# A change to a kernel

A Trainium2 kernel in raw Bass. Each change is traced through the code before it is run; then its result is given, and at the end why.

## The inputs

The reference program's inputs, by name, type and shape:

~~~text
x: float32 [64, 32, 256]
ctx_512: float32 [64, 257, 64]
L0_xattn_Wq: float32 [256, 256]
L0_xattn_Wkv_expand: float32 [512, 64]
L0_xattn_Wout: float32 [256, 256]
L0_attn_g_norm: float32 [256]
L0_attn_Wq: float32 [256, 2048]
L0_attn_Wkv: float32 [256, 256]
L0_attn_Wout: float32 [2048, 256]
L0_attn_g_out: float32 [256]
L0_ffn_Wr: float32 [16, 256]
L0_ffn_br: float32 [16]
L0_ffn_W1: float32 [1024, 256]
L0_ffn_W2: float32 [256, 1024]
L1_xattn_Wq: float32 [2048, 256]
L1_xattn_w_kc_q: float32 [16, 128, 192]
L1_xattn_w_kc_kv: float32 [16, 128, 64]
L1_xattn_W_qr: float32 [16, 192, 64]
L1_xattn_W_kr: float32 [16, 64, 64]
L1_xattn_Wo: float32 [256, 2048]
L1_attn_Wq: float32 [16, 256, 16]
L1_attn_bq: float32 [16, 16]
L1_attn_Wk: float32 [4, 256, 16]
L1_attn_bk: float32 [4, 16]
L1_attn_Wv: float32 [4, 256, 16]
L1_attn_bv: float32 [4, 16]
L1_ffn_router_w: float32 [256, 8]
L1_ffn_gate_w: float32 [8, 256, 512]
L1_ffn_up_w: float32 [8, 256, 512]
L1_ffn_down_w: float32 [8, 512, 256]
~~~

## The kernel

This version passes the check below. Parts that the changes do not touch are left out, as marked.

~~~python
# ... lines 1 to 6 stand in the diff
U32 = mybir.dt.uint32
ALU = mybir.AluOpType
ACT = mybir.ActivationFunctionType
X_AXIS = mybir.AxisListType.X
P = 128
BATCH, SEQ, DIM = 64, 32, 256
KEYS, CTX = 257, 64
TOKENS = BATCH * SEQ
TILES = TOKENS // P
TB = P // SEQ
KC = DIM // P
HEADS = 16
HD = DIM // HEADS
GROUPS = 4
PER = HEADS // GROUPS
# ... lines 22 to 27 left out
C_QMASK = 128
# ... lines 29 to 36 left out
C_SEL = 608
# ... lines 38 to 45 left out
class Link:
    def __init__(self, engine, semaphore, per):
        self.engine, self.semaphore, self.per = engine, semaphore, per
# ... lines 49 to 57 left out
def run_steps(engine, step, first, last, full_from, full_to, unroll=2, tiles=TILES):
    def alone(i):
        step(i, i % 2, lambda d: 0 <= i + d < tiles)
    for i in range(first, full_from):
        alone(i)
    count = (full_to - full_from + 1) // unroll * unroll
    with engine.Fori(full_from, full_from + count - unroll + 1, unroll) as r:
        for k in range(unroll):
            step(r + k if k else r, (full_from + k) % 2, lambda d: True)
    for i in range(full_from + count, last + 1):
        alone(i)
def row(tensor, t):
    return tensor[:, bass.ds(t, 1), :].rearrange("p a n -> p (a n)")
class Moments:
    LAST_LINKS = 12
    MANY_LINKS = 14
    def __init__(self, nc, sb, consts):
        self.nc, self.consts = nc, consts
        self.stats = sb("row_stats", [P, TILES, 6])
        self.carrier = sb("carrier", [P, 1])
        self.moments = sb("moments", [P, TILES, 2])
        self.work = sb("moments_work", [P, 8 * TILES])
        self.factors = self.work[:, 7 * TILES:8 * TILES]
# ... lines 81 to 84 left out
    def roots(self, engine, semaphore, eps, scale=1.0, tiles=range(TILES), x=None, fresh=None):
# ... lines 86 to 118 left out
class RowNorm:
    LINKS = 12
    def __init__(self, nc, sb, name, consts, eps):
        self.nc = nc
        self.eps = consts[:, C_LN + eps:C_LN + eps + 1]
        self.stats = sb(name + "_stats", [P, 6])
        self.carrier = sb(name + "_carrier", [P, 1])
        self.moments = sb(name + "_moments", [P, 2])
        self.work = sb(name + "_work", [P, 8])
        self.root = Root(nc, self.work)
# ... lines 129 to 136 left out
class Root:
    LINKS = 9
    MAGIC = 0x5F3759DF
    def __init__(self, nc, work, n=1, columns=None):
        columns = range(n) if columns is None else columns
        self.nc, self.n = nc, len(columns)
        self.links = self.LINKS if self.n == 1 else self.LINKS + 3
        self.v, self.guess, self.y0, self.a, self.y1, self.y2, self.b, self.y3 = (
            work[:, k * n + columns.start:k * n + columns.stop] for k in range(8))
# ... lines 146 to 163 left out
def wait_count(engine, semaphore, count):
    if not isinstance(count, int) or count > 0:
        engine.wait_ge(semaphore, count)
def small_attention(nc, name, scope, moments, x_sb, consts, ident, ident16, causal16, made, loaded, cross, w,
                    ctx32=None, beside=None, front=None):
    sb, pb, sem = scope(name)
# ... lines 170 to 174 left out
    xnT = [sb(f"xnT{u}", [P, KC, P]) for u in range(2)]
# ... lines 176 to 181 left out
    v_stage = [nc.dram_tensor(f"{name}_v_stage{u}", (P, own, block_w), F32, kind="Internal").ap() for u in range(2)]
# ... lines 183 to 190 left out
    ps_T, ps_q, ps_pT, ps_o = pb("ps_T"), pb("ps_q"), pb("ps_pT"), pb("ps_o")
# ... lines 192 to 197 left out
    blank, xn_ready, turned, xnT_ready = sem("blank"), sem("xn_ready"), sem("turned"), sem("xnT_ready")
# ... lines 199 to 204 left out
    o_turned, oT_ready, out_made, x_ready = (sem(n) for n in ("o_turned", "oT_ready", "out_made", "x_ready"))
    stats_taken = sem("stats_taken")
    dve_roots, dve_rest, dve_next, taken, dve_s1, dve_s2 = (sem(n) for n in ("dve_roots", "dve_rest", "dve_next", "taken", "dve_s1", "dve_s2"))
    with nc.Block() as block:
        @block.sync
        def _(sp):
            if cross:
                front.sync(sp)
            sp.wait_ge(blank, 4)
            for t in range(TILES):
                u = t % 2
                sp.wait_ge(v_ready, t + 1)
                wait_count(sp, v_in[u], 64 * (t // 2))
                sp.dma_start(v_stage[u], v_rows[u][:, :, :, :].rearrange("p r g d -> p r (g d)")).then_inc(v_staged, 16)
                sp.wait_ge(v_staged, 16 * t + 16)
                wait_count(sp, o_made, t - 1)
                for r in range(PER):
                    sp.dma_start(v_blocks[u][SEQ * r:SEQ * r + SEQ, :, r, :, :].rearrange("k b g d -> k b (g d)"),
                                 v_stage[u][:, r % own, :].rearrange("(b k) n -> k b n", b=TB)).then_inc(v_in[u], 16)
        @block.gpsimd
        def _(pool):
            def normalise(t):
                if t == TILES - 1:
                    pool.wait_ge(dve_roots, Moments.LAST_LINKS)
                wait_count(pool, turned, t)
                nc.gpsimd.tensor_scalar(xn[:, :], x_sb[:, t, :], moments.moments[:, t, 0:1], moments.factors[:, t:t + 1],
                                        ALU.subtract, ALU.mult).then_inc(xn_ready, 1)
# ... lines 232 to 254 left out
        def _(pe):
            for s, n in made:
                pe.wait_ge(s, n)
            def keep_busy(products):
                for n in range(products):
                    nc.tensor.matmul(ps_o[:, 0:DIM], ident, consts[:, 0:DIM], start=True, stop=True)
# ... lines 261 to 263 left out
            def turn(t):
                pe.wait_ge(xn_ready, t + 1)
                if not cross:
                    wait_count(pe, q1_ready, t)
                for c in range(KC):
                    last = nc.tensor.transpose(ps_T[:, c * P:(c + 1) * P], xn[:, c * P:(c + 1) * P], ident)
                last.then_inc(turned, 1)
# ... lines 271 to 297 left out
            def scores(t):
# ... lines 299 to 308 left out
                for m in range(KC):
                    for b in range(TB):
                        for p in range(2):
                            half = slice(64 * p, 64 * p + 64)
                            rows = slice(b * SEQ, (b + 1) * SEQ)
# ... lines 314 to 349 left out
            def step(i, u, live):
# ... lines 351 to 379 left out
        def _(act):
# ... lines 381 to 383 left out
            def turned_out(t, u):
                act.wait_ge(turned, t + 1)
                last = nc.scalar.copy(xnT[u][:, :, :], ps_T[:, 0:DIM].rearrange("p (c t) -> p c t", c=KC))
                if cross:
                    last = nc.scalar.copy(ctxT[u][:, :], row(ctx32, t))
                last.then_inc(xnT_ready, 1)
# ... lines 390 to 407 left out
            def outs_out(t):
                act.wait_ge(o_turned, t + 1)
                nc.scalar.copy(oT[:, :, :], ps_oT.rearrange("p (c t) -> p c t", c=KC)).then_inc(oT_ready, 1)
# ... lines 411 to 413 left out
            if cross:
                act.wait_ge(front.got_ctx[0], 32)
# ... lines 416 to 425 left out
            def step(i, u, live):
                if cross and isinstance(i, int) and i == 1:
                    act.wait_ge(front.got_ctx[1], 32)
# ... lines 429 to 444 left out
        def _(dve):
            s1, s2 = Link(dve, dve_s1, 1), Link(dve, dve_s2, 1)
            if cross:
                front.statistics(dve, 0)
                dve.wait_ge(front.stats_taken, 1)
# ... lines 450 to 458 left out
            def queries_out(t):
                dve.wait_ge(q_made, t + 1)
                mask = consts[:, C_QMASK:C_QMASK + PER]
# ... lines 462 to 470 left out
            def values_out(t, u):
                dve.wait_ge(kv_made, t + 1)
                wait_count(dve, v_staged, 16 * (t - 1))
                nc.vector.tensor_tensor(v_rows[u][:, 0, :, 0:HD], ps_v[0].rearrange("p (g d) -> p g d", g=GROUPS),
                                        w["bv"][:, :].rearrange("p (g d) -> p g d", g=GROUPS), ALU.add).then_inc(v_ready, 1)
            def outs_ready(t):
# ... lines 477 to 480 left out
                wait_count(dve, o_turned if cross else x_ready, t)
                nc.vector.tensor_tensor(outs[:, :, :], o_view[:, :, 0:HD], inverse[:, :].unsqueeze(2).to_broadcast([P, HEADS, HD]),
                                        ALU.mult).then_inc(o_ready, 1)
            def residual(t):
                if cross:
                    dve.wait_ge(out_made, t + 1)
                    nc.vector.tensor_tensor(row(x_sb, t), row(x_sb, t), ps_out, ALU.add).then_inc(x_ready, 1)
                dve.wait_ge(x_ready, t + 1)
# ... lines 489 to 507 left out
            def normalise(t):
                wait_count(dve, turned, t)
                moments.apply(t, row(x_sb, t), xn[:, :]).then_inc(xn_ready, 1)
            def step(i, u, live):
# ... lines 512 to 518 left out
                if live(2) and cross:
                    normalise(i + 2)
                    if isinstance(i, int) and i == -2:
                        front.casts()
                    elif isinstance(i, int) and i < 2:
                        front.statistics(dve, i + 2)
# ... lines 525 to 529 left out
                    softmax_rest(i)
                if live(1):
                    if cross:
                        queries_out(i + 1)
                    else:
# ... lines 535 to 542 stand in the diff
                if not cross and isinstance(i, int) and i == TILES:
                    dve.wait_ge(xn_ready, TILES)
                    dve.wait_ge(taken, 2)
# ... lines 546 to 555 stand in the diff
        self.made16, self.stats_taken = sem("made16"), sem("stats_taken")
    def sync(self, sp):
        d = self.d
        x = d["x"].rearrange("(c p) n -> p c n", p=P)
        ctx = d["ctx32"].rearrange("c (t k) -> c t k", t=TILES)
        halves = (slice(0, CTX), slice(CTX, 2 * CTX))
# ... lines 562 to 566 left out
        sp.dma_start(self.a_q[:, :, :], d["a_wq"].rearrange("(c p) n -> p c n", p=P)).then_inc(self.got_a, 16)
        for half in halves:
            sp.dma_start(self.a_kv[half, 0, :], d["a_wkv"]).then_inc(self.got_a, 16)
        for half in halves:
            sp.dma_start(self.ctx32[half, 0:X_PART, :], ctx[:, 0:X_PART, :]).then_inc(self.got_ctx[0], 16)
# ... lines 572 to 574 left out
        sp.dma_start(self.a_o[:, :, :], d["a_wo"].rearrange("(c p) n -> p c n", p=P)).then_inc(self.got_late, 16)
        for half in halves:
            sp.dma_start(self.ctx32[half, X_PART:TILES, :], ctx[:, X_PART:TILES, :]).then_inc(self.got_ctx[1], 16)
        sp.dma_start(self.consts[:, C_LOWER:C_ALL], d["consts"][:, C_LOWER:C_ALL]).then_inc(self.got_tables, 16)
    def statistics(self, dve, n):
        dve.wait_ge(self.got_x[n], 16)
        for t in range(n * X_PART, (n + 1) * X_PART):
            last = self.moments.take(t, self.x_sb[:, t, :])
        last.then_inc(self.stats_taken, 1)
    def casts(self):
        v = self.nc.vector
# ... lines 586 to 594 stand in the diff
    xnT = [sb(f"xnT{u}", [P, KC, P]) for u in range(2)]
    qT = sb("qT", [P, TB, GROUPS, PER * SEQ])
    qT_squared = sb("qT_squared", [P, TB, GROUPS, PER * SEQ])
    ones = sb("ones", [P, SEQ])
    k_squared = sb("k_squared", [P, DH])
# ... lines 600 to 621 left out
    ps_q = [pb("ps_q0"), pb("ps_q1")]
    ps_o = [pb(f"ps_o{b}") for b in range(TB)]
    ps_scores, ps_norms, ps_T = ps_o[0:3]
    ps_out, ps_kv = pb("ps_out"), pb("ps_kv")
# ... lines 626 to 628 left out
    names = ("xn_ready turned xnT_ready ones_ready k_made v_made k_sum_ready v_ready k_normed k_turned kT_ready q_made q_ready "
             "squares_ready scores_made scores_out scaled_ready exps_ready probs_ready o_made oT_ready out_made x_ready "
             "dve_roots dve_next taken dve_begun dve_chain dve_tail dve_out").split()
    s = {n: sem(n) for n in names}
    with nc.Block() as block:
        @block.tensor
        def _(pe):
            for semaphore, n in loaded:
                pe.wait_ge(semaphore, n)
            def queries(t, u, g):
                if g == 0:
                    pe.wait_ge(s["xnT_ready"], t + 1)
# ... lines 641 to 647 left out
            def turn(t):
                pe.wait_ge(s["xn_ready"], t + 1)
                for c in range(KC):
                    last = nc.tensor.transpose(ps_T[:, c * P:(c + 1) * P], xn[:, c * P:(c + 1) * P], ident)
                last.then_inc(s["turned"], 1)
# ... lines 653 to 667 left out
            def scores(t):
                pe.wait_ge(s["kT_ready"], t + 1)
                pe.wait_ge(s["q_ready"], 4 * t + 4)
                for b in range(TB):
                    rows = slice(b * SEQ, (b + 1) * SEQ)
# ... lines 673 to 675 left out
                for b in range(TB):
                    rows = slice(b * SEQ, (b + 1) * SEQ)
# ... lines 678 to 680 left out
            def weigh(t, u):
                pe.wait_ge(s["probs_ready"], t + 1)
                for b in range(TB):
                    rows = slice(SEQ * b, SEQ * (b + 1))
                    nc.tensor.matmul(ps_o[b][:, :], v[u][rows, :], probsT[rows, :], start=True, stop=True).then_inc(s["o_made"], 1)
            def finish(t, heads=range(HEADS)):
                if heads[0] == 0:
                    wait_count(pe, s["x_ready"], of_tile(t, t, t - 1))
# ... lines 689 to 693 left out
                if heads[-1] == HEADS - 1:
                    last.then_inc(s["out_made"], 1)
            def keep_busy(products, bank=ps_out):
                for n in range(products):
                    nc.tensor.matmul(bank[:, :], ident, consts[:, 0:512], start=True, stop=True)
            keep_busy(1)
            pe.wait_ge(s["ones_ready"], 1)
            def step(i, u, live):
# ... lines 702 to 710 left out
                if live(2):
                    pe.wait_ge(s["xnT_ready"], i + 3)
# ... lines 713 to 734 left out
        def _(act):
# ... lines 736 to 744 left out
            def turned_out(t, u):
                act.wait_ge(s["turned"], t + 1)
                nc.scalar.copy(xnT[u][:, :, :], ps_T[:, 0:DIM].rearrange("p (c t) -> p c t", c=KC)).then_inc(s["xnT_ready"], 1)
# ... lines 748 to 754 left out
            def outputs_out(t, b):
                act.wait_ge(s["o_made"], 4 * t + b + 1)
                nc.scalar.copy(of_tile(t, oT, oT_last)[:, :, b, :], ps_o[b][:, :].rearrange("p (h q) -> p h q", h=HEADS)).then_inc(s["oT_ready"], 1)
# ... lines 758 to 760 left out
            def step(i, u, live):
# ... lines 762 to 790 left out
        def _(dve):
# ... lines 792 to 798 left out
            for semaphore, n in loaded:
                dve.wait_ge(semaphore, n)
            def normalise(t):
                wait_count(dve, s["turned"], t)
                moments.apply(t, row(x_sb, t), xn[:, :]).then_inc(s["xn_ready"], 1)
            def out_statistics(t):
                dve.wait_ge(s["out_made"], t + 1)
# ... lines 806 to 845 left out
            def residual(t):
# ... lines 847 to 849 left out
                nc.vector.scalar_tensor_tensor(out=row(x_sb, t), in0=out_scaled[:, :], scalar=root.y3[:, of_out:of_out + 1],
                                               in1=row(x_sb, t), op0=ALU.mult, op1=ALU.add).then_inc(s["x_ready"], 1)
                out_link.end()
                dve.wait_ge(s["x_ready"], t + 1)
# ... lines 854 to 857 left out
            def step(i, u, live):
                if live(2):
                    normalise(i + 2)
# ... lines 861 to 873 left out
                    softmax_tail(i)
                if isinstance(i, int) and i == -1:
                    moments.roots(dve, s["dve_roots"], EPS_LN2, 1.0 + LN_EPS, LAST_TWO, x_sb)
                if isinstance(i, int) and i == TILES - 1:
                    dve.wait_ge(s["xn_ready"], TILES)
# ... lines 879 to 908 stand in the diff
                pe.wait_ge(semaphore, n)
            def turn(t):
                pe.wait_ge(s["xn_ready"], t + 1)
# ... lines 912 to 996 stand in the diff
                wait_count(dve, s["turned"], t)
                moments.apply(t, row(x_sb, t), xn[:, :]).then_inc(s["xn_ready"], 1)
            def choose(t):
                square = [P, blocks, blocks]
                dve.wait_ge(s["logits_made"], t + 1)
                router.tile(t)
                router(nc.vector.tensor_tensor(logits[:, :], ps_router[:, 0:blocks], br[:, :], ALU.add))
                own, other = logits[:, :].unsqueeze(2).to_broadcast(square), logits[:, :].unsqueeze(1).to_broadcast(square)
                nc.vector.tensor_tensor(above[:, :, :], other, own, ALU.is_gt)
                router(nc.vector.tensor_tensor(level[:, :, :], other, own, ALU.is_ge))
                router(nc.vector.tensor_tensor(tied[:, :, :], level[:, :, :],
# ... lines 1008 to 1019 stand in the diff
                nc.vector.tensor_tensor(row(x_sb, t), row(x_sb, t), ps_out[:, 0:DIM], ALU.add).then_inc(s["x_ready"], 1)
# ... lines 1021 to 1037 stand in the diff
def fold_weights(nc, name, scope, moments, consts, ident, loaded, raw, a_w, b_w, lastT, last_roped, early, tables_d, ctx_d):
    sb, pb, sem = scope(name)
    half, pairs, fours = HEADS // 2, HEADS // 2, HEADS // 4
    r1 = [sb(f"r1_{g}", [QC, 2, half * DC]) for g in range(2)]
    r2T = [sb(f"r2T_{g}", [P, fours, HK]) for g in range(2)]
    r2 = [sb(f"r2_{g}", [HK, half * DC]) for g in range(2)]
    aT = [sb(f"aT_{k}", [P, 2, DIM]) for k in range(fours)]
    last_cos = sb("last_cos", [BATCH, CTX])
    last_sin = sb("last_sin", [BATCH, CTX])
    last_twice = sb("last_twice", [BATCH, 2, CTX])
    ps = [pb(f"ps{n}") for n in range(8)]
# ... lines 1049 to 1053 left out
    s = {n: sem(n) for n in names}
    with nc.Block() as block:
        @block.gpsimd
        def _(pool):
            for semaphore, n in loaded:
                pool.wait_ge(semaphore, n)
            low, high = slice(0, CTX // 2), slice(CTX // 2, CTX)
            kv = raw["last"]
            cos = consts[0:BATCH, C_LASTCOS:C_LASTCOS + CTX]
            sin = consts[0:BATCH, C_LASTSIN:C_LASTSIN + CTX]
# ... lines 1064 to 1073 left out
        def _(sp):
            early.load_tables(sp, tables_d)
            for t in range(2):
                early.load_keys(sp, ctx_d, t, t)
            sp.wait_ge(s["last_ready"], 2)
            sp.dma_start(last_roped, last_twice[:, 0, :]).then_inc(s["stored"], 16)
            sp.wait_ge(s["stored"], 16)
        @block.tensor
        def _(pe):
            mm = nc.tensor.matmul
            for semaphore, n in loaded:
# ... lines 1085 to 1157 left out
        def _(dve):
# ... lines 1159 to 1176 left out
        def _(act):
# ... lines 1178 to 1198 left out
class RopedKeys:
    SLOTS = CTX // 8
    def __init__(self, nc, sem, wide, narrow):
        self.nc = nc
        wide = wide.rearrange("p c n -> p (c n)")
        narrow = narrow.rearrange("p c n -> p (c n)")
        row = self.SLOTS * CTX
        self.cos, self.sin = wide[:, 0:row], wide[:, row:2 * row]
        self.kv_raw = [wide[:, 2 * row:3 * row], wide[:, 3 * row:4 * row]]
        self.kv_cos, self.kv_sin = (narrow[:, n * row:(n + 1) * row].rearrange("p (j d) -> p j d", d=CTX) for n in range(2))
        self.kv_twice = narrow[:, 2 * row:4 * row].rearrange("p (j n d) -> p j n d", n=2, d=CTX)
        self.s = {n: sem(n) for n in "raw_in0 raw_in1 tables_in pool_products twice_ready".split()}
# ... lines 1211 to 1221 left out
    def multiply(self, pool, t, u, products_free):
# ... lines 1223 to 1226 left out
        half = self.SLOTS // 2
        raw, cos, sin = (tile.rearrange("p (j d) -> p j d", d=CTX) for tile in (self.kv_raw[u], self.cos, self.sin))
# ... lines 1229 to 1241 left out
def latent_attention(nc, name, scope, moments, x_sb, consts, ident, early, ctx_d, last_roped, a_w, b_w, lastT, background=None):
    sb, pb, sem = scope(name)
# ... lines 1244 to 1248 left out
    xnT = sb("xnT", [P, KC, P])
# ... lines 1250 to 1267 left out
    inverse_d = nc.dram_tensor(f"{name}_inverse_rows", (TB, 2, DIM), F32, kind="Internal").ap()
# ... lines 1269 to 1279 left out
    with nc.Block() as block:
        @block.sync
        def _(sp):
            def raw(t, u):
# ... lines 1284 to 1297 left out
            def step(t, u, live):
# ... lines 1299 to 1310 left out
        def _(pool):
# ... lines 1312 to 1315 left out
            half = early.SLOTS // 2
# ... lines 1317 to 1334 left out
            def step(t, u, live):
# ... lines 1336 to 1341 left out
        def _(pe):
            def turn(t):
                pe.wait_ge(s["xn_ready"], t + 1)
                for c in range(KC):
                    last = nc.tensor.transpose(ps_turn[:, c * P:(c + 1) * P], xn[:, c * P:(c + 1) * P], ident)
                last.then_inc(s["turned"], 1)
# ... lines 1348 to 1367 left out
            def last_key(t, u):
                if isinstance(t, int) and t == 0:
                    pe.wait_ge(s["blank"], 4)
                for b in range(TB):
                    for odd in range(2):
                        rows = slice(64 * odd, 64 * odd + 64)
# ... lines 1374 to 1380 left out
            def scores(t, u, g):
                for n in range(2):
                    for b in range(TB):
                        for odd in range(2):
                            rows = slice(64 * odd, 64 * odd + 64)
# ... lines 1386 to 1389 left out
            def weigh_slots(u, first):
                for j in range(first, first + 4):
                    for b in range(TB):
                        for odd in range(2):
                            rows = slice(SEQ * b, SEQ * b + SEQ)
# ... lines 1395 to 1397 left out
            def weigh_tail(u):
                for b in range(TB):
                    for odd in range(2):
                        rows = slice(SEQ * b, SEQ * b + SEQ)
# ... lines 1402 to 1404 left out
            def keep_busy(products):
                for n in range(products):
                    nc.tensor.matmul(ps_turn[:, :], ident, consts[:, 0:512], start=True, stop=True)
# ... lines 1408 to 1421 left out
            def step(t, u, live):
# ... lines 1423 to 1491 left out
            def turned_out(t):
                act.wait_ge(s["turned"], t + 1)
                nc.scalar.copy(xnT[:, :, :], ps_turn[:, 0:DIM].rearrange("p (c t) -> p c t", c=KC)).then_inc(s["xnT_ready"], 1)
# ... lines 1495 to 1529 left out
            def normalise(t):
                wait_count(dve, s["turned"], t)
                moments.apply(t, row(x_sb, t), xn[:, :]).then_inc(s["xn_ready"], 1)
# ... lines 1533 to 1629 left out
SLOTS = TILES + EXPERTS - 1
# ... lines 1631 to 1633 left out
def attention_and_experts(nc, name, scope, moments, x_sb, consts, ident, ident16, causal16, loaded, w, router_w, spare, room,
                          gate_w, up_w, down_w, load_pool, got_gates, got_f, out):
    sb, pb, sem = scope(name)
# ... lines 1637 to 1641 left out
    xnT = [sb(f"xnT{u}", [P, KC, P]) for u in range(2)]
# ... lines 1643 to 1648 left out
    v_stage = [nc.dram_tensor(f"{name}_v_stage{u}", (P, GROUPS * vd), F32, kind="Internal").ap() for u in range(2)]
# ... lines 1650 to 1685 left out
    ps_T, ps_q, ps_pT, ps_o = pb("ps_T"), pb("ps_q"), pb("ps_pT"), pb("ps_o")
# ... lines 1687 to 1692 left out
    ps_x, ps_h, ps_y = ps_T, ps_pT, ps_o
# ... lines 1694 to 1703 left out
    def rows(t, first=0, last=DIM):
# ... lines 1705 to 1714 left out
    with nc.Block() as block:
# ... lines 1716 to 1743 left out
            def normalise(t):
                if t == TILES - 1:
                    pool.wait_ge(s["dve_roots"], Moments.LAST_LINKS)
                wait_count(pool, s["turned"], t)
                g.tensor_scalar(xn[:, :], x_sb[:, t, :], moments.moments[:, t, 0:1], moments.factors[:, t:t + 1],
                                ALU.subtract, ALU.mult).then_inc(s["xn_ready"], 1)
# ... lines 1750 to 1812 left out
        def _(pe):
            mm = nc.tensor.matmul
            def keep_busy(products, bank):
                for n in range(products):
                    mm(bank, ident, consts[:, 0:512], start=True, stop=True)
# ... lines 1818 to 1820 left out
            def turn(t):
                pe.wait_ge(s["xn_ready"], t + 1)
                wait_count(pe, s["q1_ready"], t)
                for c in range(KC):
                    last = nc.tensor.transpose(ps_T[:, c * P:(c + 1) * P], xn[:, c * P:(c + 1) * P], ident)
                last.then_inc(s["turned"], 1)
# ... lines 1827 to 1841 left out
            def scores(t):
# ... lines 1843 to 1849 left out
                for m in range(KC):
                    for b in range(TB):
                        for p in range(2):
                            half = slice(64 * p, 64 * p + 64)
# ... lines 1854 to 1886 left out
            def route(t):
                pe.wait_ge(s["rowT_ready"], t + 1)
                if t == 0:
                    pe.wait_ge(s["centred"], 1)
                for c in range(KC):
                    last = mm(ps_logits[:, t * EXPERTS:(t + 1) * EXPERTS], rowT[t % 2][:, c, :], centred_w[:, c, :],
                              start=(c == 0), stop=(c == KC - 1))
                last.then_inc(s["logits_made"], 1)
            def step(i, u, live):
# ... lines 1896 to 1968 left out
            def down(j, expert):
                pe.wait_ge(s["hT_ready"], j + 1)
                wait_count(pe, s["y_ready"], j)
                for f in range(fc):
                    last = mm(ps_y[:, 0:DIM], hT[:, f, :], down_w[:, bass.ds(expert, 1), f, :].rearrange("p a n -> p (a n)"),
                              start=(f == 0), stop=(f == fc - 1))
                last.then_inc(s["y_made"], 1)
# ... lines 1976 to 1990 left out
        def _(act):
            nc.scalar.activation(tried[:, :], ident[:, 0:1], ACT.Exp)
            def turned_out(t, u):
                act.wait_ge(s["turned"], t + 1)
                nc.scalar.copy(xnT[u][:, :, :], ps_T[:, 0:DIM].rearrange("p (c t) -> p c t", c=KC)).then_inc(s["xnT_ready"], 1)
# ... lines 1996 to 2022 left out
            def step(i, u, live):
# ... lines 2024 to 2066 left out
        def _(dve):
# ... lines 2068 to 2116 left out
            def step(i, u, live):
# ... lines 2118 to 2135 left out
                if isinstance(i, int) and i == len(EARLY) + 2:
                    dve.wait_ge(s["o_ready"], len(EARLY) + 1)
                    dve.wait_ge(s["xn_ready"], len(EARLY))
                    moments.aggregate(EARLY).then_inc(s["early_stats"], 1)
                if isinstance(i, int) and i == TILES - 1:
                    dve.wait_ge(s["xn_ready"], TILES)
# ... lines 2142 to 2146 left out
            v.tensor_tensor(x_sb[:, TILES - 1, :], x_sb[:, TILES - 1, :], outs[:, :, :].rearrange("p h d -> p (h d)"), ALU.add)\
             .then_inc(s["x_ready"], 1)
# ... lines 2149 to 2155 left out
            dve.wait_ge(s["logits_made"], TILES)
# ... lines 2157 to 2204 left out
            v.tensor_scalar(slot_expert[:, :], slot_sum[:, :], float(EXPERTS - 1), None, ALU.min).then_inc(s["experts_ready"], 1)
# ... lines 2206 to 2209 left out
            v.tensor_scalar(token[:, :], token_sum[:, :], float(TOKENS), None, ALU.add).then_inc(s["token_ready"], 1)
            def slot_step(j, u, live):
# ... lines 2212 to 2214 left out
                if live(-1):
                    dve.wait_ge(s["h_turned"], j)
                    v.tensor_copy(hT[:, :, :], ps_h[:, :].rearrange("p (f t) -> p f t", f=fc)).then_inc(s["hT_ready"], 1)
# ... lines 2218 to 2221 left out
            run_steps(dve, slot_step, 0, SLOTS, 1, SLOTS - 1, 2, SLOTS)
def program(nc, d, out):
# ... lines 2224 to 2229 left out
    with outer:
        def scope(name, stack=outer):
            def sb(n, shape, dt=F32):
                return stack.enter_context(nc.sbuf_tensor(f"{name}_{n}", shape, dt))
            def pb(n, width=512, dt=F32):
                return stack.enter_context(nc.psum_tensor(f"{name}_{n}", [P, width], dt))
            def sem(n):
                semaphore = nc.alloc_semaphore(f"{name}_{n}")
# ... lines 2238 to 2240 left out
            return sb, pb, sem
        sb, pb, sem = scope("all")
        x_sb = sb("x", [P, TILES, DIM])
        consts = sb("consts", [P, C_ALL])
        ident16 = sb("ident16", [P, P], BF16)
        causal16 = sb("causal16", [P, HEADS * SEQ // 2], BF16)
        ident = consts[:, C_IDENT:C_IDENT + P]
        moments = Moments(nc, sb, consts)
        c_r = sb("c_r", [P, KC, 16])
# ... lines 2250 to 2256 stand in the diff
        lastT = sb("lastT", [P, BATCH + SEQ])
        last_roped = nc.dram_tensor("last_roped", (BATCH, CTX), F32, kind="Internal").ap()
        got_d = sem("got_d")
        e_q = sb("e_q", [P, KC, DIM])
        e_k = sb("e_k", [P, KC, DIM])
        e_v = sb("e_v", [P, KC, GROUPS * HD])
        e_bias = {n: sb(f"e_{n}", [P, KC]) for n in ("bq", "bk")}
        e_bias["bv"] = sb("e_bv", [P, GROUPS * HD])
        bv_row = nc.dram_tensor("bv_row", (1, GROUPS * HD), F32, kind="Internal").ap()
        bv_laid = sem("bv_laid")
        f_r = sb("f_r", [P, KC, EXPERTS])
        got_e = sem("got_e")
        got_gates, got_f = sem("got_gates"), sem("got_f")
        era1 = outer.enter_context(ExitStack())
        sb1, _, _ = scope("w", era1)
        a_q = sb1("a_q", [P, KC, DIM])
        a_kv = sb1("a_kv", [P, 1, 2 * DIM])
        a_o = sb1("a_o", [P, KC, DIM])
        ctx32 = sb1("ctx32", [P, TILES, P])
        b_q = sb1("b_q", [P, KC, HEADS * DH])
        b_kv = sb1("b_kv", [P, KC, 2 * DH])
        b_o = sb1("b_o", [P, HEADS, DIM])
        b_g = sb1("b_g", [P, KC])
        b_gout = sb1("b_gout", [P, DIM])
# ... lines 2281 to 2287 stand in the diff
            pool.dma_start(b_g[:, :], d["b_g"]).then_inc(got_bq, 16)
            pool.dma_start(b_kv[:, :, :], chunks(d["b_wkv"])).then_inc(got_bq, 16)
            for c in range(KC):
                pool.dma_start(b_q[:, c, :], d["b_wq"][c * P:(c + 1) * P, :]).then_inc(got_bq, 16)
            pool.wait_ge(got_bq, 64)
            pool.dma_start(b_o[:, :, :], chunks(d["b_wo"])).then_inc(got_b, 16)
            pool.dma_start(b_gout[:, :], d["b_gout"].partition_broadcast(P)).then_inc(got_b, 16)
            pool.dma_start(c_r[:, :, :], chunks(d["c_wr"])).then_inc(got_c, 16)
            pool.dma_start(c_br[:, :], d["c_br"].partition_broadcast(P)).then_inc(got_c, 16)
# ... lines 2297 to 2301 left out
            pool.dma_start(c_1[:, :, :], chunks(d["c_w1"])).then_inc(got_c, 16)
            pool.dma_start(c_2[:, :, :], chunks(d["c_w2"])).then_inc(got_c, 16)
        phase = ExitStack()
        with phase:
            small_attention(nc, "xattn0", lambda n: scope(n, phase), moments, x_sb, consts, ident, ident16[:, :], causal16[:, :],
                            [(front.got_first, 16)], [(front.got_a, 48)], True,
                            {"q": a_q, "k": a_kv[:, :, 0:DIM], "v": a_kv[:, :, DIM:2 * DIM], "o": a_o}, ctx32, load_and_scale, front)
        phase = ExitStack()
        with phase:
            shared_key_attention(nc, "attn0", lambda n: scope(n, phase), moments, x_sb, consts, ident, [(got_b, 32), (b_scaled, KC * (1 + HEADS * DH // SCALED))],
# ... lines 2312 to 2314 left out
        sb2, _, _ = scope("raw", era2)
        raw = {
            "q": sb2("q", [P, HEADS, DIM]),
            "cq": sb2("cq", [QC, 2, HEADS, HK]),
            "qr": sb2("qr", [DR, HEADS, DCQ]),
            "kr": sb2("kr", [DR, HEADS, DC]),
            "ckv": sb2("ckv", [HK, HEADS, DC]),
# ... lines 2322 to 2348 stand in the diff
            fold_weights(nc, "fold", lambda n: scope(n, phase), moments, consts, ident, [(got_d, 7 * 16)], raw,
                         d_a, d_b, lastT, last_roped, keys_early, d["consts"], d["ctx"])
        release_semaphores()
        era2.close()
        era3 = outer.enter_context(ExitStack())
        sb3, _, _ = scope("moe", era3)
        f_gate = sb3("gate", [P, EXPERTS, KC, INNER])
        def load_gates(sp):
            for e in range(EXPERTS):
                sp.dma_start(f_gate[:, e, :, :], chunks(d["f_gate"][e])).then_inc(got_gates, 16)
        def load_ups_and_downs(pool):
            for dst, src in ((f_up, d["f_up"]), (f_down, d["f_down"])):
                for e in range(EXPERTS):
                    pool.dma_start(dst[:, e, :, :], chunks(src[e])).then_inc(got_f, 16)
                    yield
        phase = ExitStack()
        with phase:
            latent_attention(nc, "xattn1", lambda n: scope(n, phase), moments, x_sb, consts, ident, keys_early, d["ctx"], last_roped,
                             d_a, d_b, lastT, load_gates)
        f_up = sb3("up", [P, EXPERTS, KC, INNER])
        f_down = sb3("down", [P, EXPERTS, INNER // P, DIM])
        phase = ExitStack()
        with phase:
            attention_and_experts(nc, "attn1", lambda n: scope(n, phase), moments, x_sb, consts, ident, ident16[:, :], causal16[:, :],
                                  [(got_e, 7 * 16)], {"q": e_q, "k": e_k, "v": e_v, **e_bias}, f_r,
                                  [wide[:, :, :].rearrange("p c n -> p (c n)") for wide in (c_1, c_2, d_a)], d_b[:, :, :].rearrange("p c n -> p (c n)"),
                                  f_gate, f_up, f_down, load_ups_and_downs, got_gates, got_f, out)
def _tables(np):
# ... lines 2377 to 2379 left out
    t[:, C_QMASK:C_QMASK + PER] = ((p // HD % PER)[:, None] == np.arange(PER)) * HD ** -0.5
# ... lines 2381 to 2400 left out
def kernel(**inputs):
# ... lines 2402 to 2406 left out
    ctx = a["ctx_512"]
# ... lines 2408 to 2451 left out
~~~

## The check

Each version is built for the chip and then run in the instruction-level simulator with its race detector on. The run must end, and the outputs must be finite and agree with the reference within bounds. A version can fail by a data race, a semaphore race, a deadlock, NaN or inf, wrong values, a read of memory that it has not written, or a refusal by the build. The simulator fills memory that was never written with NaN and refuses most reads of bytes that still belong to an earlier tile.

## Change 1, to the kernel above

~~~diff
--- before.py
+++ after.py
@@ -1,6 +1,7 @@
 import concourse.bass as bass
 from concourse import mybir
 from contextlib import ExitStack
+import itertools
 F32 = mybir.dt.float32
 BF16 = mybir.dt.bfloat16
 I32 = mybir.dt.int32
@@ -535,8 +536,6 @@
                         values_out(i + 1, 1 - u)
                 if live(-2) and not (cross and isinstance(i, int) and i == TILES):
                     residual(i - 2)
-                if cross and isinstance(i, int) and i == TILES + 1:
-                    front.selector(dve)
                 if cross and isinstance(i, int) and i == 1:
                     dve.wait_ge(front.stats_taken, 4)
                     moments.roots(dve, dve_rest, EPS_LN, 1.0, range(X_PART, TILES))
@@ -546,10 +545,10 @@
                     moments.roots(dve, dve_next, EPS_LN, 1.0, ALL_BUT_LAST)
             run_steps(dve, step, -2, TILES + 1, 2, TILES - 3)
 class Front:
-    def __init__(self, nc, sem, d, moments, x_sb, consts, a_q, a_kv, a_o, ctx32, sel16, ident16, causal16):
+    def __init__(self, nc, sem, d, moments, x_sb, consts, a_q, a_kv, a_o, ctx32, ident16, causal16):
         self.nc, self.d, self.moments, self.x_sb, self.consts = nc, d, moments, x_sb, consts
         self.a_q, self.a_kv, self.a_o, self.ctx32 = a_q, a_kv, a_o, ctx32
-        self.sel16, self.ident16, self.causal16 = sel16, ident16, causal16
+        self.ident16, self.causal16 = ident16, causal16
         self.got_first, self.got_a, self.got_late, self.got_tables = (sem(n) for n in ("got_first", "got_a", "got_late", "got_tables"))
         self.got_x = [sem(f"got_x{n}") for n in range(TILES // X_PART)]
         self.got_ctx = [sem(f"got_ctx{n}") for n in range(2)]
@@ -586,9 +585,6 @@
         v.tensor_copy(self.ident16[:, :], self.consts[:, C_IDENT:C_IDENT + P]).then_inc(self.made16, 1)
         v.tensor_copy(self.causal16[:, :].rearrange("p (h k) -> p h k", h=HEADS // 2),
                       self.consts[:, C_CAUSAL:C_CAUSAL + SEQ].unsqueeze(1).to_broadcast([P, HEADS // 2, SEQ])).then_inc(self.made16, 1)
-    def selector(self, dve):
-        dve.wait_ge(self.got_tables, 16)
-        self.nc.vector.tensor_copy(self.sel16[:, :], self.consts[0:16, C_SEL:C_SEL + 1024]).then_inc(self.made16, 1)
 def shared_key_attention(nc, name, scope, moments, x_sb, consts, ident, loaded, wq, wkv, wo, g_out):
     sb, pb, sem = scope(name)
     xn = sb("xn", [P, DIM])
@@ -879,30 +875,46 @@
                     dve.wait_ge(s["taken"], 1)
                     moments.roots(dve, s["dve_next"], EPS_LN, 1.0, ALL_BUT_TWO)
             run_steps(dve, step, -2, TILES + 1, 2, TILES - 3)
-def block_routed_ffn(nc, name, scope, moments, x_sb, consts, ident, loaded, wr, br, w1, w2, sel16, background=None):
+def block_routed_ffn(nc, name, scope, moments, x_sb, consts, ident, loaded, wr, br, w1, w2, background=None):
     sb, pb, sem = scope(name)
     blocks, top_k, chunks = 16, 4, 8
     xn = sb("xn", [P, DIM])
-    xnT = sb("xnT", [P, KC, P])
+    xnT = [sb(f"xnT{u}", [P, KC, P]) for u in range(2)]
     logits = sb("logits", [P, blocks])
     above = sb("above", [P, blocks, blocks])
     level = sb("level", [P, blocks, blocks])
     tied = sb("tied", [P, blocks, blocks])
     beaten = sb("beaten", [P, blocks, blocks])
     rank = sb("rank", [P, blocks])
-    mask = sb("mask", [P, blocks])
-    maskT = sb("maskT", [blocks, P], BF16)
+    mask, maskT = sb("mask", [P, SEQ]), sb("maskT", [P, SEQ])
+    mask_rows = [nc.dram_tensor(f"{name}_mask_rows{u}", (blocks, P), F32, kind="Internal").ap() for u in range(2)]
+    spread = [sb(f"spread{u}", [P, chunks, P]) for u in range(2)]
     hidden = [sb(f"hidden{u}", [P, chunks, P]) for u in range(2)]
     masked = [sb(f"masked{u}", [P, chunks, P]) for u in range(2)]
     ps_T, ps_router, ps_out = pb("ps_T"), pb("ps_router"), pb("ps_out")
     ps_h = [pb("ps_h0"), pb("ps_h1")]
-    ps_mask = pb("ps_mask", 1024)
-    names = ("xn_ready turned xnT_ready logits_made mask_ready mask_turned maskT_ready h_made h_ready spread masked_ready "
+    names = ("xn_ready turned xnT_ready logits_made mask_ready maskT_ready mask_out spread0 spread1 h_made h_ready masked_ready "
              "out_made x_ready dve_roots dve_router").split()
     s = {n: sem(n) for n in names}
     with nc.Block() as block:
-        if background:
-            block.sync(background)
+        @block.gpsimd
+        def _(pool):
+            for t, _ in zip(itertools.count(), background(pool)):
+                if t < TILES:
+                    pool.wait_ge(s["xn_ready"], t + 1)
+        @block.sync
+        def _(sp):
+            for t in range(TILES):
+                u = t % 2
+                sp.wait_ge(s["maskT_ready"], t + 1)
+                wait_count(sp, s[f"spread{u}"], 32 * (t // 2))
+                for b in range(TB):
+                    sp.dma_start(mask_rows[u][:, b * SEQ:(b + 1) * SEQ], maskT[b * SEQ:b * SEQ + blocks, :]).then_inc(s["mask_out"], 16)
+                sp.wait_ge(s["mask_out"], 64 * t + 64)
+                wait_count(sp, s["masked_ready"], t - 1)
+                rows = mask_rows[u].rearrange("(f h) n -> h f n", h=2)
+                for h in range(2):
+                    sp.dma_start(spread[u][64 * h:64 * h + 64, :, :], rows[h].partition_broadcast(64)).then_inc(s[f"spread{u}"], 16)
         @block.tensor
         def _(pe):
             for semaphore, n in loaded:
@@ -912,85 +924,64 @@
                 for c in range(KC):
                     last = nc.tensor.transpose(ps_T[:, c * P:(c + 1) * P], xn[:, c * P:(c + 1) * P], ident)
                 last.then_inc(s["turned"], 1)
-            def route(t):
+            def route(t, u):
                 pe.wait_ge(s["xnT_ready"], t + 1)
+                wait_count(pe, s["mask_ready"], t)
                 for c in range(KC):
-                    last = nc.tensor.matmul(ps_router[:, 0:blocks], xnT[:, c, :], wr[:, c, :], start=(c == 0), stop=(c == KC - 1))
+                    last = nc.tensor.matmul(ps_router[:, 0:blocks], xnT[u][:, c, :], wr[:, c, :], start=(c == 0), stop=(c == KC - 1))
                 last.then_inc(s["logits_made"], 1)
-            def turn_mask(t):
-                pe.wait_ge(s["mask_ready"], t + 1)
-                nc.tensor.transpose(ps_router[0:blocks, P:2 * P], mask[:, :], ident).then_inc(s["mask_turned"], 1)
-            def up(t):
+            def up(t, u):
                 for half in range(2):
                     wait_count(pe, s["h_ready"], 2 * t + half - 1)
                     for j in range(chunks // 2):
                         f = half * chunks // 2 + j
                         for c in range(KC):
-                            last = nc.tensor.matmul(ps_h[half][:, j * P:(j + 1) * P], w1[:, c, f * P:(f + 1) * P], xnT[:, c, :],
+                            last = nc.tensor.matmul(ps_h[half][:, j * P:(j + 1) * P], w1[:, c, f * P:(f + 1) * P], xnT[u][:, c, :],
                                                     start=(c == 0), stop=(c == KC - 1))
                     last.then_inc(s["h_made"], 1)
-            def spread(t):
-                pe.wait_ge(s["maskT_ready"], t + 1)
-                wait_count(pe, s["masked_ready"], t)
+            def down(t, u):
+                pe.wait_ge(s["masked_ready"], t + 1)
+                wait_count(pe, s["x_ready"], t)
                 for f in range(chunks):
-                    last = nc.tensor.matmul(ps_mask[:, f * P:(f + 1) * P], sel16[:, f * P:(f + 1) * P], maskT[:, :],
-                                            start=True, stop=True)
-                last.then_inc(s["spread"], 1)
-            def down(t, u, half):
-                if half == 0:
-                    pe.wait_ge(s["masked_ready"], t + 1)
-                    wait_count(pe, s["x_ready"], t)
-                for f in range(half * chunks // 2, (half + 1) * chunks // 2):
                     last = nc.tensor.matmul(ps_out[:, 0:DIM], masked[u][:, f, :], w2[:, f, :], start=(f == 0), stop=(f == chunks - 1))
-                if half == 1:
-                    last.then_inc(s["out_made"], 1)
+                last.then_inc(s["out_made"], 1)
             def step(i, u, live):
                 if isinstance(i, int) and i == TILES:
                     keep_busy(2, ps_h[0])
                 if live(0):
-                    up(i)
-                if live(1):
-                    turn(i + 1)
+                    up(i, u)
+                if live(2):
+                    turn(i + 2)
                 if live(-1):
-                    down(i - 1, 1 - u, 0)
-                if live(0):
-                    turn_mask(i)
-                if live(-1):
-                    down(i - 1, 1 - u, 1)
-                if live(0):
-                    spread(i)
-                if live(1):
-                    route(i + 1)
+                    down(i - 1, 1 - u)
+                if live(2):
+                    route(i + 2, u)
             def keep_busy(products, bank=ps_out):
                 for n in range(products):
                     nc.tensor.matmul(bank[:, :], ident, consts[:, 0:512], start=True, stop=True)
             keep_busy(1)
-            run_steps(pe, step, -1, TILES, 2, TILES - 2)
+            run_steps(pe, step, -2, TILES, 2, TILES - 3)
         @block.scalar
         def _(act):
-            def maskT_out(t):
-                act.wait_ge(s["mask_turned"], t + 1)
-                nc.scalar.copy(maskT[:, :], ps_router[0:blocks, P:2 * P]).then_inc(s["maskT_ready"], 1)
             def gelu(t, u):
                 for half in range(2):
                     act.wait_ge(s["h_made"], 2 * t + half + 1)
                     n = chunks // 2
                     nc.scalar.activation(hidden[u][:, half * n:(half + 1) * n, :], ps_h[half][:, :].rearrange("p (f t) -> p f t", f=n),
                                          ACT.Gelu).then_inc(s["h_ready"], 1)
-            def turned_out(t):
+            def turned_out(t, u):
                 act.wait_ge(s["turned"], t + 1)
-                nc.scalar.copy(xnT[:, :, :], ps_T[:, 0:DIM].rearrange("p (c t) -> p c t", c=KC)).then_inc(s["xnT_ready"], 1)
+                nc.scalar.copy(xnT[u][:, :, :], ps_T[:, 0:DIM].rearrange("p (c t) -> p c t", c=KC)).then_inc(s["xnT_ready"], 1)
             def step(i, u, live):
                 if live(0):
                     gelu(i, u)
-                if live(1):
-                    turned_out(i + 1)
-                if live(0):
-                    maskT_out(i)
-            run_steps(act, step, -1, TILES - 1, 2, TILES - 2)
+                if live(2):
+                    turned_out(i + 2, u)
+            run_steps(act, step, -2, TILES - 1, 2, TILES - 3)
         @block.vector
         def _(dve):
             router = Link(dve, s["dve_router"], 5)
+            nc.vector.memset(mask[:, :], 0.0)
             for semaphore, n in loaded:
                 dve.wait_ge(semaphore, n)
             def normalise(t):
@@ -1008,12 +999,15 @@
                                                consts[:, C_LOWER:C_LOWER + 256].rearrange("p (i j) -> p i j", i=blocks), ALU.mult))
                 router(nc.vector.tensor_tensor(beaten[:, :, :], above[:, :, :], tied[:, :, :], ALU.max))
                 router(nc.vector.reduce_sum(rank[:, :], beaten[:, :, :], axis=X_AXIS))
-                nc.vector.tensor_scalar(mask[:, :], rank[:, :], float(top_k), None, ALU.is_lt).then_inc(s["mask_ready"], 1)
+                nc.vector.tensor_scalar(mask[:, 0:blocks], rank[:, :], float(top_k), None, ALU.is_lt).then_inc(s["mask_ready"], 1)
                 router.end()
+                dve.wait_ge(s["mask_ready"], t + 1)
+                wait_count(dve, s["mask_out"], 64 * t)
+                nc.vector.transpose(maskT[:, :], mask[:, :]).then_inc(s["maskT_ready"], 1)
             def apply_mask(t, u):
                 dve.wait_ge(s["h_ready"], 2 * t + 2)
-                dve.wait_ge(s["spread"], t + 1)
-                nc.vector.tensor_tensor(masked[u][:, :, :].rearrange("p f t -> p (f t)"), ps_mask[:, :],
+                dve.wait_ge(s[f"spread{u}"], 16 * t + 32 - 16 * u)
+                nc.vector.tensor_tensor(masked[u][:, :, :].rearrange("p f t -> p (f t)"), spread[u][:, :, :].rearrange("p f t -> p (f t)"),
                                         hidden[u][:, :, :].rearrange("p f t -> p (f t)"), ALU.mult).then_inc(s["masked_ready"], 1)
             def residual(t):
                 dve.wait_ge(s["out_made"], t + 1)
@@ -1021,17 +1015,17 @@
                 dve.wait_ge(s["x_ready"], t + 1)
                 moments.take(t, row(x_sb, t))
             def step(i, u, live):
+                if live(0):
+                    apply_mask(i, u)
+                if live(3):
+                    normalise(i + 3)
                 if live(-1):
                     residual(i - 1)
-                if live(0):
-                    apply_mask(i, u)
                 if live(2):
-                    normalise(i + 2)
-                if live(1):
-                    choose(i + 1)
+                    choose(i + 2)
                 if isinstance(i, int) and i == -1:
                     moments.roots(dve, s["dve_roots"], EPS_LN, 1.0, LAST_TWO, x_sb)
-            run_steps(dve, step, -2, TILES, 2, TILES - 3)
+            run_steps(dve, step, -3, TILES, 2, TILES - 4)
 SCALED = 256
 DC, DCQ, DR, HK = 64, 192, 64, 128
 QC = DCQ // 2
@@ -2250,7 +2244,6 @@
         c_br = sb("c_br", [P, 16])
         c_1 = sb("c_1", [P, KC, 1024])
         c_2 = sb("c_2", [P, 8, DIM])
-        sel16 = sb("sel16", [16, 1024], BF16)
         got_c = sem("got_c")
         d_a = sb("d_a", [P, KC, HEADS * DC])
         d_b = sb("d_b", [P, HEADS // 2, DIM])
@@ -2281,7 +2274,7 @@
         got_bq, got_b, b_scaled = sem("got_bq"), sem("got_b"), sem("b_scaled")
         def chunks(ap):
             return ap.rearrange("(c p) n -> p c n", p=P)
-        front = Front(nc, sem, d, moments, x_sb, consts, a_q, a_kv, a_o, ctx32, sel16, ident16, causal16)
+        front = Front(nc, sem, d, moments, x_sb, consts, a_q, a_kv, a_o, ctx32, ident16, causal16)
         def load_and_scale(pool):
             pool.wait_ge(front.got_ctx[1], 32)
             pool.wait_ge(front.got_tables, 16)
@@ -2322,27 +2315,38 @@
             "o": sb2("o", [HK, HEADS, DIM]),
             "last": sb2("last", [BATCH, CTX]),
         }
-        def load_d(sp):
-            sp.dma_start(raw["qr"][:, :, :], d["d_wqr"]).then_inc(got_d, 16)
-            sp.dma_start(raw["kr"][:, :, :], d["d_wkr"]).then_inc(got_d, 16)
-            sp.dma_start(raw["cq"][:, :, :, :], d["d_wcq"].rearrange("(j q) h k -> q j h k", j=2)).then_inc(got_d, 16)
-            sp.dma_start(raw["ckv"][:, :, :], d["d_wckv"]).then_inc(got_d, 16)
-            sp.dma_start(raw["o"][:, :, :], chunks(d["d_wo"])).then_inc(got_d, 16)
-            sp.dma_start(raw["q"][:, :, :], chunks(d["d_wq"])).then_inc(got_d, 16)
-            sp.dma_start(raw["last"][:, :], d["ctx"][:, (KEYS - 1) * CTX:]).then_inc(got_d, 16)
+        def load_d(pool):
+            pool.dma_start(raw["qr"][:, :, :], d["d_wqr"]).then_inc(got_d, 16)
+            yield
+            pool.dma_start(raw["kr"][:, :, :], d["d_wkr"]).then_inc(got_d, 16)
+            yield
+            pool.dma_start(raw["cq"][:, :, :, :], d["d_wcq"].rearrange("(j q) h k -> q j h k", j=2)).then_inc(got_d, 16)
+            yield
+            pool.dma_start(raw["ckv"][:, :, :], d["d_wckv"]).then_inc(got_d, 16)
+            yield
+            pool.dma_start(raw["o"][:, :, :], chunks(d["d_wo"])).then_inc(got_d, 16)
+            yield
+            pool.dma_start(raw["q"][:, :, :], chunks(d["d_wq"])).then_inc(got_d, 16)
+            yield
+            pool.dma_start(raw["last"][:, :], d["ctx"][:, (KEYS - 1) * CTX:]).then_inc(got_d, 16)
+            yield
             for dst, src in ((e_q, d["e_wq"]), (e_k, d["e_wk"]), (e_v, d["e_wv"]), (f_r, d["f_wr"])):
-                sp.dma_start(dst[:, :, :], chunks(src)).then_inc(got_e, 16)
+                pool.dma_start(dst[:, :, :], chunks(src)).then_inc(got_e, 16)
+                yield
             for n in ("bq", "bk"):
-                sp.dma_start(e_bias[n][:, :], d[f"e_{n}"]).then_inc(got_e, 16)
+                pool.dma_start(e_bias[n][:, :], d[f"e_{n}"]).then_inc(got_e, 16)
+                yield
+            yield
             for c in range(KC):
-                sp.dma_start(bv_row[:, c * 2 * HD:(c + 1) * 2 * HD].rearrange("a (h d) -> (a h) d", h=2),
+                pool.dma_start(bv_row[:, c * 2 * HD:(c + 1) * 2 * HD].rearrange("a (h d) -> (a h) d", h=2),
                              d["e_bv"][:, c].rearrange("(h r d) -> r h d", h=2, r=PER)[0], allow_slow_non_contiguous=True).then_inc(bv_laid, 16)
-            sp.wait_ge(bv_laid, 32)
-            sp.dma_start(e_bias["bv"][:, :], bv_row.partition_broadcast(P)).then_inc(got_e, 16)
+            pool.wait_ge(bv_laid, 32)
+            yield
+            pool.dma_start(e_bias["bv"][:, :], bv_row.partition_broadcast(P)).then_inc(got_e, 16)
         phase = ExitStack()
         with phase:
             block_routed_ffn(nc, "ffn0", lambda n: scope(n, phase), moments, x_sb, consts, ident, [(got_c, 64)],
-                             c_r, c_br, c_1, c_2, sel16, load_d)
+                             c_r, c_br, c_1, c_2, load_d)
         keys_early = RopedKeys(nc, lambda n: sem(f"keys_{n}"), c_1[:, :, :], c_2[:, :, :])
         phase = ExitStack()
         with phase:
~~~

### Trace

1. Hunks in order.
- Import of `itertools`.
- DVE step of `small_attention`: the call `front.selector(dve)` goes, with its wait on `got_tables` and one increment of `made16`.
- `Front`: `sel16` and `selector` go.
- `block_routed_ffn` storage: `xnT` doubles, `mask` and `maskT` become [128, 32], `mask_rows` (DRAM) and `spread` (SBUF) are new, and `ps_mask` (two banks) goes. Semaphores `mask_turned` and `spread` go; `mask_out`, `spread0` and `spread1` come.
- Pool and SP blocks are new; `load_d` becomes a generator on Pool.
- PE: `turn_mask` and `spread` go; `turn` and `route` move to two tiles ahead.
- ACT: `maskT_out` goes.
- DVE: a memset, a 32x32 transpose, a masked multiply from SBUF, and a new step order.
- `program`: `sel16` goes, and calls are updated.

2. `got_tables`. `choose` reads `consts[:, C_LOWER:C_LOWER + 256]`, which arrives under `got_tables`, and the DVE wait is gone. Does any order remain? `load_and_scale` has `pool.wait_ge(front.got_tables, 16)`, and `shared_key_attention` is given `b_scaled` in `loaded`, on which its DVE waits. The increment of `b_scaled` stands in left-out lines, but the name and its place point to that pool routine, after the wait. `made16` now reaches 2; no printed wait asks for 3.

3. Mask layout. DVE transposes 32x32 blocks, as the Trainium skill's VectorE page states, so `maskT[32b+e, k] = mask[32b+k, e]`. Columns 16 to 31 of `mask` come from the memset, so all 32 read columns are written. SP copies `maskT[b*SEQ:b*SEQ + blocks, :]`, [16, 32], into `mask_rows[u][:, 32b:32b+32]`. With "(f h) n -> h f n", `spread[64h+p, f, n]` is the mask of block 2f+h, which owns hidden units 128f+64h to +63. The values match what `hidden` needs: [64, 8, 128] on both sides of each copy.

4. Semaphores of the mask path. Four copies of 16 make 64 per tile, and `sp.wait_ge(s["mask_out"], 64 * t + 64)` demands all of them.
- `spread{u}` gains 32 per tile of its parity. DVE waits 16t+32-16u: t=0 gives 32, t=1 gives 32, t=2 gives 64, t=15 gives 256, which is eight tiles of 32.
- The next tile of that parity waits `masked_ready` >= t-1 (t=2: 1), so `spread[u]` is read before it is replaced.
- `mask_rows[u]` waits 32*(t//2) first, so its earlier readers are done.
- DVE waits `mask_out` >= 64t before rewriting `maskT`.
No wait here can be met by a different tile's increments.

5. Loops. DVE runs -3..1 alone, 2..11 in the loop, then 12..16; parity stays even at k=0. PE runs -2..1, 2..13, 14..16. ACT runs -2..1, 2..13, 14..15. First trips: DVE normalises 0, PE turns 0, ACT copies into `xnT[0]`, PE routes 0, and DVE, after normalising 1, chooses 0. In a middle step i, `choose(i+2)` needs `route(i+2)`, which needs `choose(i+1)` from the step before; `down(i-1)` needs `apply_mask(i-1)`. `normalise(i+3)` needs `turn(i+2)`, which PE issues before `down(i-1)`. No cycle appears.

6. `xnT`, `ps_T`, `ps_router`. `turned_out(i+2, u)` overwrites what `up(i, u)` reads, but ACT first runs `gelu(i, u)`, which waits `h_made` 2i+2. `turn(i+2)` overwrites `ps_T` after `route(i+1)` waited `xnT_ready` i+2. `route(t)` waits `mask_ready` >= t, which follows the read of `ps_router` on DVE. These accesses are held apart.

7. Pool. `load_d` yields between copies; the `xn_ready` waits ask at most for 15 or 16 of 16 normalises. `bv_laid` reaches 32 before the broadcast, and `got_e` still totals seven copies. Pool reads no PSUM.

8. Space. Growth per partition is 8 KiB of `spread`, 1 KiB of `xnT` and about 256 bytes for the masks, less 2 KiB for `sel16` and the old small masks. The total cannot be formed from printed lines. PSUM falls from seven banks to five.

9. `ps_h`, the neighbour of the removed PE waits. `up(t, u)` waits `h_ready` 2t+half-1 before each half: for t=15, 29 before `ps_h[0]` and 30 before `ps_h[1]`. Those cover only the GELUs of tile 14. After `up(15)`, ACT reads `ps_h[0]` in `gelu(15)` on `h_made` >= 31. Question: what holds PE's next write of `ps_h[0]` until that read ends?

10. The next write is at i = 16: `keep_busy(2, ps_h[0])`, placed first in `step`, two products over all 512 columns. Between `up(15)` and it, PE at i=15 has `live(2)` false, so there is no `turn` or `route`; only `down(14)` remains, with `masked_ready` >= 15 and `x_ready` >= 14. `masked_ready` 15 is `apply_mask(14)`, which needs `h_ready` 30. `x_ready` 14 is `residual(13)`. Neither reaches `h_ready` 31.

11. Did removed code order it? Formerly at i=15 PE ran `spread(15)`, with `pe.wait_ge(s["maskT_ready"], t + 1)`, so 16; ACT made that increment in `maskT_out(15)`, which followed `gelu(15)` on ACT's strict FIFO. That wait carried the GELU's end to PE. It went with the removal, and now `maskT_ready` comes from DVE and is awaited by SP only.

12. Consequence. PE may overwrite `ps_h[0]` while ACT reads it for tile 15. `down(14)` may have had its waits met long before, so nothing delays PE. The PSUM page warns that TensorE writing and ScalarE reading one bank and quadrant collide, with no hardware arbitration. Between the two accesses there is no semaphore path on any schedule.

13. Weighing. The mask path, the indices and the step orders hold; the space total is open, and a refusal there is only possible. The unordered pair on `ps_h[0]` at the last step is certain from the printed lines, and would also spoil values, but the detector should report the pair itself. The forecast is a data race between `keep_busy(2, ps_h[0])` on PE and `gelu(15)` on ACT.

Verdict before the run: it fails with a data race (chance of passing: 5 in 100).

### Result

The version failed with a data race.

~~~text
PsumBankConflict: PSUM bank conflict (core 0): PE WRITE(ffn0_ps_h0) and the earlier Activation READ(ffn0_ps_h0) both use PSUM bank 3, partitions 0-31, and nothing orders them: the earlier instruction is Activation instruction #448 and engine PE is only synchronized with Activation instructions through #447.
Prior Instruction I-3159 : ACT Activation wait:S[ffn0_h_made]>=31 out=[dt.float32@ffn0_hidden1_set:[[1024, 128], [1, 512]]] in=[dt.float32@ffn0_ps_h0_set:[[512, 128], [1, 512]], 0, 1, 0] func=ActivationFunctionType.Gelu  update:S[ffn0_h_ready]++1
Current Instruction I-3087 :  PE Matmult out=[dt.float32@ffn0_ps_h0_set:[[512, 128], [1, 512]]] in=[dt.float32@all_consts_set:[[2016, 128], [1, 512]], dt.float32@all_consts_set:[[2016, 128], [1, 128]]] start_tensor_calc=True stop_tensor_calc=True tile_size=(128, 128) tile_position=(0, 0) 
~~~

## Trying a fix

Trace steps 9 to 12 found this: PE's write `I-3087` is `keep_busy(2, ps_h[0])`, and the earlier read `I-3159`, Activation #448 behind `h_made` >= 31, is the first half of `gelu(15)`. The repair needs `h_ready` >= 2*16 - 1 = 31, which that read increments.

~~~diff
--- before.py
+++ after.py
@@ -948,4 +948,5 @@
             def step(i, u, live):
                 if isinstance(i, int) and i == TILES:
+                    pe.wait_ge(s["h_ready"], 2 * TILES - 1)
                     keep_busy(2, ps_h[0])
                 if live(0):
~~~

The 31st increment of `h_ready` comes from the very read named in the message, so PE now writes `ps_h[0]` only after it ends. The 32nd follows on ACT in order, so the count cannot race. No deadlock arises: `gelu(15)` needs only `up(15)`, which PE issued a step earlier. No space changes. A later fault, perhaps in the Pool loads or the following phases, could still have been hidden; the printed waits show none. Chance of passing: 87 in 100.

The patched version passed the check.

The pass confirms that `h_ready` >= 31 orders the filler after the first half of `gelu(15)`, and that no later fault stops the check; the patched version was not run on a chip. The patch cures the fault. Another cure is to give the filler the bank of `ps_T`: `route(15)` has already waited for the last read of `ps_T`, through `xnT_ready` 16.

## Why change 1 failed

The deciding rule is from the Trainium skill's PSUM page: TensorE and ScalarE on one bank and quadrant must be kept apart by semaphores, because the hardware does not arbitrate. Before the change the wait in `spread(15)` did so, since ACT issued `maskT_out(15)` after the GELU. A chip has nothing else to order them: an overlap raises the collision error and may corrupt the read, and whether one occurs is a matter of timing.

The trace in hindsight. Steps 9 to 11 decided it: the counts 29 and 30, then the removed `maskT_ready` wait. The pair in the message is the one forecast.

Step 13 says the pair "would also spoil values". The failing run shows only that nothing orders the two accesses; whether data is harmed depends on timing: the filler may write before the GELU reads, overlap with the read, or come after it, and only the last is harmless.

Step 1 calls the SP block new. Only its body is: before the change `block.sync(background)` ran `load_d` on SP.

Step 2 rested on left-out lines for the increment of `b_scaled`, and step 8 left the space total open. The patched version keeps both as the failing one has them, so the simulator check and the build accept them.

To carry over. When a change removes an engine's work together with its semaphore waits, list that engine's later accesses to PSUM, filler matmuls such as `keep_busy` included. Recount, in the loop and in its first and last trips, whether the remaining waits still order each of them against the other engines' accesses to the same bank and quadrant.
